# A change to a kernel

A Trainium2 kernel in Tile for eight cores. Each change is traced through the code before it is run; then its result is given, and at the end why.

## The inputs

From the reference program:

~~~python
kernel_name = 'mk_adj_resnorm_d1_adj_r2_11efc2'
_drawn_inputs = setup_float32
def setup_float32(seed: int=0):
    np.random.seed(seed)
    _w = jnp.asarray
    def _rec_inputs():
        import jax
        import jax.numpy as jnp
        _gk = jax.random.key(0)
        x = -0.0005207 + 1.001 * jax.random.normal(jax.random.fold_in(_gk, 1), (4096, 256), jnp.float32)
        _w = (1.0 + jnp.arange(4096, dtype=jnp.float32)) ** (-0.5)
        _w = _w / _w.mean()
        _pij = jnp.clip(0.00195312 * _w[:, None] * _w[None, :], 0.0, 1.0)
        _a = jax.random.uniform(jax.random.fold_in(_gk, 2), (4096, 4096)) < _pij
        _af = _a.astype(jnp.float32)
        adj = _af
        return (x, adj)
    x, adj = _rec_inputs()
    def _L0_gnn_setup():
        import jax, jax.numpy as jnp
        import numpy as np
        N = 2048
        INPUT_DIM = 256
        KEY_DIM = 64
        OUT_DIM = 256
        N_HEADS = 8
        def _xavier_normal(key, shape, gain):
            fan_in, fan_out = (shape[-2], shape[-1])
            std = gain * (2.0 / (fan_in + fan_out)) ** 0.5
            return jax.random.normal(key, shape, dtype=jnp.float32) * std
        key = jax.random.key(0)
        kx, ka, kk, kq, kv, ko = jax.random.split(key, 6)
        gain = 2.0 ** 0.5
        node_matrix = jax.random.normal(kx, (N, INPUT_DIM), dtype=jnp.float32)
        adjacency_matrix = jax.random.randint(ka, (N, N), 0, 2).astype(jnp.float32)
        Wks = _xavier_normal(kk, (N_HEADS, INPUT_DIM, KEY_DIM), gain)
        Wqs = _xavier_normal(kq, (N_HEADS, INPUT_DIM, KEY_DIM), gain)
        Wvs = _xavier_normal(kv, (N_HEADS, INPUT_DIM, KEY_DIM), gain)
        Wo = _xavier_normal(ko, (N_HEADS, KEY_DIM, OUT_DIM), gain)
        return {'node_matrix': node_matrix, 'adjacency_matrix': adjacency_matrix, 'Wks': Wks, 'Wqs': Wqs, 'Wvs': Wvs, 'Wo': Wo}
    _L0_gnn_all = _L0_gnn_setup()
    _L0_gnn_in = {k: v for k, v in _L0_gnn_all.items() if k in ('Wks', 'Wqs', 'Wvs', 'Wo')}
    del _L0_gnn_all
    return {'x': x, 'adj': adj, 'L0_gnn_Wks': _L0_gnn_in['Wks'], 'L0_gnn_Wqs': _L0_gnn_in['Wqs'], 'L0_gnn_Wvs': _L0_gnn_in['Wvs'], 'L0_gnn_Wo': _L0_gnn_in['Wo']}
def setup_float32(seed=0):
    import zlib
    import numpy as np
    out = dict(_drawn_inputs(seed))
    spreads = {}
    factors = {}
    for name, (base, spread) in spreads.items():
        noise = np.random.default_rng([zlib.crc32(name.encode()), seed]).standard_normal(out[name].shape)
        drawn = base * np.exp(spread * noise) if base else spread * noise
        out[name] = jnp.asarray(drawn.astype(out[name].dtype))
    for name, factor in factors.items():
        out[name] = (out[name] * factor).astype(out[name].dtype)
    return out
def setup_inputs():
    return {k: jnp.asarray(v).astype(jnp.bfloat16) for k, v in setup_float32(0).items()}
~~~

## The kernel

This version passes the check below.

~~~python
import ml_dtypes
import numpy as np
import concourse.bass as bass
from concourse import mybir
dt = mybir.dt
ALU = mybir.AluOpType
ACTF = mybir.ActivationFunctionType
AX = mybir.AxisListType
BF, F32, I32, U32 = dt.bfloat16, dt.float32, dt.int32, dt.uint32
BIG = 1.0e16
BLOCKS = ((0, 512, 48), (512, 1024, 40), (1536, 1024, 32), (2560, 1024, 24), (3584, 512, 16))
NCAND = sum(b[2] for b in BLOCKS)
TAKE = (11, 9, 6, 6, 0)
NEAR = (30, 24, 20, 18, 12)
NNEAR = sum(NEAR) - 32
PARTS = ((1, 0, 128), (2, 0, 128), (3, 0, 128), (0, 32, 128), (0, 0, 32))
NREST = NCAND - 32
def input_shard_spec():
    return {}
def groups_of_rows():
    deg = np.minimum(256.0 / np.sqrt(1.0 + 8.0 * np.arange(512)), 256.0) + 1.0
    tot, cnt = np.zeros(32), np.zeros((32, 4), int)
    g, k = np.zeros(512, int), np.zeros(512, int)
    for n in range(512):
        free = [l for l in range(32) if cnt[l, n % 4] < 4]
        l = min(free, key=lambda i: (tot[i] + (16 - cnt[i].sum()) * 5.0, i))
        g[n], k[n] = l, cnt[l].sum()
        cnt[l, n % 4] += 1
        tot[l] += deg[n]
    return g, k
def constants():
    bf = ml_dtypes.bfloat16
    g, k = groups_of_rows()
    n = np.arange(512)
    ind = np.zeros((128, 4, 32), np.float32)
    ind[n % 128, n // 128, g] = 2.0 ** (k + 8)
    p = np.arange(128)
    sel = np.zeros((128, 4, 2, 8, 16), np.float32)
    for t in range(4):
        for lq in range(8):
            for kk in range(16):
                sel[p % 32 == 8 * t + lq, t, kk // 8, lq, kk] = 1
    msk = np.zeros((128, 4, 32), np.float32)
    msk[p, p // 32, :] = 1
    rep = np.zeros((128, 8, 8, 16), np.float32)
    for h in range(8):
        rep[p, p // 16, h, p % 16] = -BIG
    ident = np.eye(128, dtype=np.float32)
    bits = np.zeros((128, NCAND + 33), np.int32)
    o = 0
    om = NCAND + 1
    for (start, _, cap), take in zip(BLOCKS, TAKE):
        bits[:, o : o + cap] = 0x40000000 | start // 512
        bits[:, om : om + take] = start + 8 * (p // 32)[:, None]
        o, om = o + cap, om + take
    bits[:, :NCAND] |= (p // 32 << 3)[:, None]
    bits[:, NCAND] = 1 << (p % 8)
    q = 16 * g + k
    rows = np.zeros((128, 10, 4), np.int32)
    for core in range(8):
        rows[q % 128, core, q // 128] = 8 * n + core
    for i, (t, lo, hi) in enumerate(PARTS):
        here = (q // 128 == t) & (q % 128 >= lo) & (q % 128 < hi)
        rows[q[here] % 128 - lo, 8 + i // 4, i % 4] = n[here]
    iota = np.arange(256).reshape(1, 256).astype(bf)
    places = np.broadcast_to(2.0 ** (np.arange(16, dtype=np.float32) + 8), (128, 16))
    first = np.concatenate([ind.reshape(128, -1).astype(bf), ident.astype(bf), rows.reshape(128, -1).view(bf)], 1)
    rest = np.concatenate([a.reshape(128, -1) for a in (sel, msk, rep, places)], 1).astype(bf)
    return first, rest, bits, iota
def kernel(tc, ins, outs):
    nc = tc.nc
    x, adj = ins["x"], ins["adj"]
    wk, wq, wv, wo = (ins["L0_gnn_" + n] for n in ("Wks", "Wqs", "Wvs", "Wo"))
    out = outs[0]
    c_first, c_rest, c_bits, c_iota = constants()
    d_first = nc.inline_tensor(c_first, name="c_first")
    d_rest = nc.inline_tensor(c_rest, name="c_rest")
    d_bits = nc.inline_tensor(c_bits, name="c_bits")
    d_iota = nc.inline_tensor(c_iota, name="c_iota")
    adj_n = adj[:, :].rearrange("(u p r) m -> r p u m", u=4, r=8)
    out_n = out[:, :].rearrange("(n r) d -> n (r d)", r=8)
    with tc.sbuf_pool(name="per", bufs=1) as per:
        first = per.tile([128, c_first.shape[1]], BF, name="first")
        rest = per.tile([128, c_rest.shape[1]], BF, name="rest")
        bits = per.tile([128, NCAND + 33], I32, name="bits")
        iota = per.tile([1, 256], BF, name="iota")
        nodes_q = per.tile([128, 4], I32, name="nodes_q")
        ones = per.tile([128, 32], BF, name="ones")
        eps = per.tile([128, 1], F32, name="eps")
        A = [per.tile([128, 4, cols], BF, name=f"A{b}") for b, (_, cols, _) in enumerate(BLOCKS)]
        xq = per.tile([128, 4, 256], BF, name="xq")
        GT = per.tile([128, 2, 32, 128], BF, name="GT")
        YT = per.tile([128, 2, 8, 512], BF, name="YT")
        wq_s = per.tile([128, 2, 8, 64], BF, name="wq_s")
        wk_s = per.tile([128, 2, 8, 64], BF, name="wk_s")
        wv_s = per.tile([128, 2, 8, 64], BF, name="wv_s")
        wo_s = per.tile([128, 4, 256], BF, name="wo_s")
        nc.vector.memset(ones[:], 1.0)
        nc.vector.memset(eps[:], 1e-5)
        nc.scalar.dma_start(out=first[:], in_=d_first[:, :])
        nc.scalar.dma_start(out=iota[:], in_=d_iota[:, :])
        pid = nc.partition_id()
        nc.scalar.preload_act_table_set("natural_log_exp_and_others")
        def block(b):
            start, cols, _ = BLOCKS[b]
            return nc.sync.dma_start(out=A[b][:], in_=adj_n[bass.ds(pid, 1), :, :, start : start + cols])
        for b in range(4):
            last = block(b)
        with tc.issue_after(last.ins):
            last = nc.sync.dma_start(out=bits[:], in_=d_bits[:, :])
        def later_loads():
            nc.gpsimd.memset(A[4][0:1, 0, 0:1], 0.0)
            start, cols, _ = BLOCKS[4]
            loads = [(A[4][:], adj_n[bass.ds(pid, 1), :, :, start : start + cols])]
            def weights(w, ws):
                for c in range(2):
                    loads.append((ws[:, c, :, :], w[:, c * 128 : (c + 1) * 128, :].rearrange("h d k -> d h k")))
            weights(wk, wk_s)
            weights(wq, wq_s)
            loads.append((rest[:], d_rest[:, :]))
            weights(wv, wv_s)
            loads.append((wo_s[:], wo[:, :, :].rearrange("(a b) k o -> (b k) a o", b=2)))
            before = last
            for to, of in loads:
                with tc.issue_after(before.ins):
                    before = nc.sync.dma_start(out=to, in_=of)
        ind = first[:, 0:128].rearrange("p (u l) -> p u l", u=4)
        ident = first[:, 128:256]
        rows_i = first[:, 256:336].bitcast(I32).rearrange("p (r t) -> p r t", t=4)
        sel = rest[:, 0:1024].rearrange("p (t h f) -> p t h f", t=4, h=2)
        msk = rest[:, 1024:1152].rearrange("p (s r) -> p s r", s=4)
        rep = rest[:, 1152:2176].rearrange("p (l f) -> p l f", l=8)
        bit = bits[:, NCAND : NCAND + 1]
        rows = first[:, 320:336].bitcast(U32)
        every = [per.tile([hi - lo, 8, 256], BF, name=f"every{i}") for i, (_, lo, hi) in enumerate(PARTS)]
        flags = per.tile([128, 8, 16], BF, name="flags")
        class Tail:
            def __init__(self, i, sb, pp, tag="e", bufs=1):
                t, lo, hi = PARTS[i]
                self.tag, self.bufs = tag, bufs
                self.i, self.t, self.lo, self.n, self.sb, self.pp = i, t, lo, hi - lo, sb, pp
            def heads(self):
                q = 128 * self.t + self.lo
                self.pz = self.pp.tile([128, 4, 128], F32, name="pz", tag=self.tag, bufs=self.bufs)
                for a in range(4):
                    for b in range(2):
                        for c in range(2):
                            nc.tensor.matmul(self.pz[64 * b : 64 * b + 64, a, 0 : self.n], lhsT=wv_s[:, c, 2 * a + b, :], rhs=YT[:, c, 2 * a + b, q : q + self.n], start=c == 0, stop=c == 1)
            def heads_out(self, copy=nc.scalar.copy):
                self.ZT = self.sb.tile([128, 4, 128], BF, name="ZT", bufs=2)
                copy(self.ZT[:, :, 0 : self.n], self.pz[:, :, 0 : self.n])
            def residual(self):
                self.po = self.pp.tile([128, 256], F32, name="po", tag=self.tag, bufs=self.bufs)[0 : self.n, :]
                nc.tensor.matmul(self.po, lhsT=ident[:, self.lo : self.lo + self.n], rhs=xq[:, self.t, :], start=True, stop=False)
            def outputs(self):
                for a in range(4):
                    nc.tensor.matmul(self.po, lhsT=self.ZT[:, a, 0 : self.n], rhs=wo_s[:, a, :], start=False, stop=a == 3)
            def moments(self):
                st = self.sb.tile([128, 6], F32, name="bst", bufs=2)[0 : self.n, :]
                self.mv = self.sb.tile([128, 2], F32, name="mv", bufs=2)[0 : self.n, :]
                nc.vector.bn_stats(out=st, in_=self.po)
                nc.vector.bn_aggr(out=self.mv, in_=st)
            def root(self):
                self.rs = rs = self.sb.tile([128, 2], F32, name="rs", bufs=2)[0 : self.n, :]
                nc.scalar.activation(rs[:, 0:1], self.mv[:, 1:2], ACTF.Ln, bias=eps[0 : self.n, :])
                nc.scalar.activation(rs[:, 1:2], rs[:, 0:1], ACTF.Exp, scale=-0.5)
            def center(self):
                self.ctr = self.sb.tile([128, 256], F32, name="ctr")[0 : self.n, :]
                nc.vector.tensor_scalar(self.ctr, self.po, self.mv[:, 0:1], None, ALU.subtract)
            def scaled(self):
                self.mine = self.sb.tile([128, 256], BF, name="mine", bufs=5)[0 : self.n, :]
                nc.vector.tensor_scalar(self.mine, self.ctr, self.rs[:, 1:2], None, ALU.mult)
            def norm(self):
                self.mine = self.sb.tile([128, 256], BF, name="mine", bufs=5)[0 : self.n, :]
                nc.vector.tensor_scalar(self.mine, self.po, self.mv[:, 0:1], self.rs[:, 1:2], ALU.subtract, ALU.mult)
        def send(t, cc):
            cc.remote_dma_broadcast_einops(every[t.i][:], t.mine, remote_sem=cc.sems[t.i], repeat="R p f -> S p R f")
            cc.wait_inc(cc.sems[t.i], 16, acquire=[every[t.i][:]])
        stores = []
        def store(t):
            one = nc.gpsimd.indirect_dma_start(
                out=out_n, out_offset=bass.IndirectOffsetOnAxis(ap=rows[0 : t.n, t.i : t.i + 1], axis=0), in_=every[t.i][:].rearrange("p r d -> p (r d)"), in_offset=None
            )
            for other in stores:
                tc.declare_no_dep(one.ins, other, reason="the parts hold different rows")
            stores.append(one.ins)
        group = [list(range(8))]
        with tc.sbuf_pool(name="fast", bufs=1) as fs, tc.psum_pool(name="fastp", bufs=2) as pp:
            with tc.collective(replica_groups=group, shared_outs=[flags[:]] + [e[:] for e in every], sems=6) as cc:
                full = attention(tc, x, pid, A, nodes_q, rows_i, xq, GT, YT, wq_s, wk_s, ind, ident, iota, ones, sel, msk, rep, bit, bits, flags, fs, pp, cc, Tail, send, store, later_loads)
        with tc.If(full > 0):
            dense(tc, x, A, GT, YT, ind, rest[:, 2176:2192], ident)
            with tc.sbuf_pool(name="again", bufs=1) as sb, tc.psum_pool(name="againp", bufs=2) as pp:
                parts = [Tail(i, sb, pp) for i in range(len(PARTS))]
                with tc.collective(replica_groups=group, shared_outs=[e[:] for e in every], sems=len(PARTS)) as cc:
                    for t in parts:
                        for stage in (t.heads, t.heads_out, t.residual, t.outputs, t.moments, t.root, t.norm):
                            stage()
                        send(t, cc)
                stores.clear()
                for t in parts:
                    store(t)
def attention(tc, x, pid, A, nodes_q, rows_i, xq, GT, YT, wq_s, wk_s, ind, ident, iota, ones, sel, msk, rep, bit, bits, flags, fs, pp, cc, Tail, send, store, later_loads):
    nc = tc.nc
    ovf = fs.tile([128, 8], F32, name="ovf")
    idxM = fs.tile([128, 3, 32], U32, name="idxM")
    idxS = fs.tile([128, 16], U32, name="idxS")
    B4 = fs.tile([128, 4, 192], BF, name="B4")
    Bh = [fs.tile([128, 128 * m], BF, name=f"Bh{l}") for l, m in enumerate((4, 2))]
    nc.vector.memset(Bh[0][:, 448:512], 1.0)
    nc.vector.memset(Bh[1][:, 128:192], 1.0)
    cand = fs.tile([128, NCAND], F32, name="cand")
    ki = fs.tile([128, NCAND], I32, name="ki")
    km = fs.tile([128, 32], I32, name="km")
    kr = fs.tile([128, NREST], I32, name="kr")
    Ps = [fs.tile([128, 512], BF, name=f"Pp{i}") for i in range(4)]
    for t in Ps:
        nc.vector.memset(t[:, 192:320], 0.0)
    def self_loops(b):
        start, cols, _ = BLOCKS[b]
        for u in range(4):
            lo, hi = max(start, 1024 * u), min(start + cols, 1024 * u + 1024)
            if lo < hi:
                v = A[b][:, u, lo - start : hi - start].rearrange("p (n r) -> p n r", r=8)[:, :, bass.ds(pid, 1)]
                d = slice((lo - 1024 * u) // 8, (hi - 1024 * u) // 8)
                one = nc.vector.tensor_tensor(out=v, in0=v, in1=ident[:, d].unsqueeze(2), op=ALU.max)
        return one
    for b in range(4):
        looped = self_loops(b)
        if b == 1:
            nc.vector.tensor_copy(out=nodes_q[:].unsqueeze(1), in_=rows_i[:, bass.ds(pid, 1), :])
            for t in range(4):
                gathered = nc.gpsimd.indirect_dma_start(out=xq[:, t, :], out_offset=None, in_=x[:, :], in_offset=bass.IndirectOffsetOnAxis(ap=nodes_q[:, t : t + 1].bitcast(U32), axis=0))
            with tc.issue_after(gathered.ins):
                later_loads()
    srcs, keys, offs = [], [], []
    kim = fs.tile([128, 32], I32, name="kim")
    o = om = near = far = 0
    def key(b):
        start, cols, cap = BLOCKS[b]
        n = cols // 4
        pw = pp.tile([128, 256], F32, name="pw", tag="a")
        av = A[b][:].rearrange("p u (a s e) -> p u s e a", s=4, e=8)
        io = iota[:].rearrange("p (e a) -> p e a", e=8)[:, :, 0 : n // 8]
        for s in range(4):
            nc.tensor.matmul(pw[32 * s : 32 * s + 32, 0:n], lhsT=ones[0:1, :], rhs=io, start=True, stop=False, tile_position=(0, 32 * s))
        for u in range(4):
            for s in range(4):
                keyed = nc.tensor.matmul(pw[32 * s : 32 * s + 32, 0:n], lhsT=ind[:, u, :], rhs=av[:, u, s, :, :], start=False, stop=u == 3, tile_position=(0, 32 * s))
        srcs.append(pw[:, 0:n])
        keys.append(fs.tile([128, n], F32, name=f"key{b}"))
        return keyed
    for b in range(4):
        keyed = key(b)
    for b, (_, _, cap) in enumerate(BLOCKS):
        offs.append((o, om, near, far))
        o, om, near, far = o + cap, om + TAKE[b], near + NEAR[b] - TAKE[b], far + cap - NEAR[b]
    def rounds(b, lo, hi):
        o = offs[b][0]
        for r in range(lo, hi):
            m8 = cand[:, o + 8 * r - 8 : o + 8 * r]
            if r:
                nc.vector.match_replace(out=keys[b][:], in_to_replace=m8, in_values=srcs[b], imm_value=-1.0)
                srcs[b] = keys[b][:]
            nc.vector.max(out=cand[:, o + 8 * r : o + 8 * r + 8], in_=srcs[b])
    def take(b, dst, at, lo, hi, copy):
        o = offs[b][0]
        copy(ki[:, o + lo : o + hi], cand[:, o + lo : o + hi])
        nc.vector.scalar_tensor_tensor(dst[:, at : at + hi - lo], ki[:, o + lo : o + hi], 5, bits[:, o + lo : o + hi], ALU.logical_shift_left, ALU.bitwise_or)
    def close(b, copy):
        rounds(b, -(-TAKE[b] // 8), -(-NEAR[b] // 8))
        take(b, kr, offs[b][2], TAKE[b], NEAR[b], copy)
    for b in range(4):
        rounds(b, 0, -(-TAKE[b] // 8))
        o, om = offs[b][0:2]
        (nc.scalar.copy if b < 3 else nc.vector.tensor_copy)(kim[:, om : om + TAKE[b]], cand[:, o : o + TAKE[b]])
        if b < 2:
            close(b, nc.scalar.copy)
    m1 = fs.tile([128, 32], I32, name="m1")
    m2 = fs.tile([128, 32], I32, name="m2")
    nc.vector.tensor_scalar(m1[:], kim[:], 5, 7, ALU.logical_shift_right, ALU.bitwise_and)
    nc.vector.tensor_scalar(m2[:], kim[:], 31, 5, ALU.bitwise_and, ALU.logical_shift_left)
    nc.vector.tensor_tensor(out=m1[:], in0=m1[:], in1=bits[:, NCAND + 1 :], op=ALU.add)
    nc.vector.tensor_tensor(out=m1[:], in0=m1[:], in1=m2[:], op=ALU.add)
    listed = nc.vector.transpose(out=idxM[:, 0, :], in_=m1[:].bitcast(U32))
    with tc.issue_after(looped.ins):
        close(2, nc.vector.tensor_copy)
    with tc.issue_after(listed.ins):
        self_loops(4)
        close(3, nc.vector.tensor_copy)
    with tc.issue_after(keyed.ins):
        key4 = key(4)
    close(4, nc.vector.tensor_copy)
    for b in range(4):
        o, om = offs[b][0:2]
        nc.vector.scalar_tensor_tensor(km[:, om : om + TAKE[b]], kim[:, om : om + TAKE[b]], 5, bits[:, o : o + TAKE[b]], ALU.logical_shift_left, ALU.bitwise_or)
    kn = fs.tile([128, NNEAR], F32, name="kn")
    sq = fs.tile([128, 32], F32, name="sq")
    sp = fs.tile([32, 64], I32, name="sp")
    krf, spf = kr[:].bitcast(F32), sp[:].bitcast(F32)
    src = krf[:, 0:NNEAR]
    for r in range(4):
        nc.vector.max(out=sq[:, 8 * r : 8 * r + 8], in_=src)
        if r < 3:
            nc.vector.match_replace(out=kn[:], in_to_replace=sq[:, 8 * r : 8 * r + 8], in_values=src, imm_value=0.0)
            src = kn[:]
    c3 = fs.tile([32, 4, 24], F32, name="c3")
    for s in range(4):
        nc.vector.tensor_copy(c3[:, s, :], sq[32 * s : 32 * s + 32, 8:32])
    c3v = c3[:].rearrange("p s r -> p (s r)")
    nc.vector.memset(c3v[0:1, :], 0.0)
    for q in range(4):
        nc.vector.max(out=spf[:, 32 + 8 * q : 40 + 8 * q], in_=c3v)
        nc.vector.tensor_copy(spf[:, 8 * q : 8 * q + 8], sq[32 * q : 32 * q + 32, 0:8])
        nc.vector.match_replace(out=c3v, in_to_replace=spf[:, 32 + 8 * q : 40 + 8 * q], in_values=c3v, imm_value=0.0)
    st = fs.tile([32, 2, 32], U32, name="st")
    nodes(nc, fs, sp[:], 32, 64, "s", st[:])
    stv = st[:].rearrange("p a (x y) -> p a x y", y=2)
    for par in range(2):
        for hi in range(2):
            d = 64 * par + 32 * hi
            spilled = nc.vector.tensor_copy(out=idxS[d : d + 32, :], in_=stv[:, hi, :, par])
    def gather(idx, name, bufs):
        t = fs.tile([128, 256], BF, name=name, bufs=bufs)
        nc.gpsimd.indirect_dma_start(out=t[:], out_offset=None, in_=x[:, :], in_offset=bass.IndirectOffsetOnAxis(ap=idx, axis=0))
        return t
    pairs = [4, 5, 6, 7, 8, 9, 10, 11, 12, 13, 14, 15, 1, 2, 3]
    members = {pr: [2 * pr, 2 * pr + 1] for pr in pairs}
    xm, xs = {}, {}
    def main_rows(prs):
        for pr in prs:
            for l in members[pr]:
                xm[l] = gather(idxM[:, 0, l : l + 1], "xm", 30)
    def spill_rows(prs):
        for pr in prs:
            xs[pr] = gather(idxS[:, pr : pr + 1], "xs", 15)
    class Pair:
        def __init__(self, pr):
            self.pr, self.gs = pr, members[pr]
        def gather(self):
            main_rows([self.pr])
            spill_rows([self.pr])
        def rows(self):
            self.pt = pp.tile([128, 2, 3, 128], BF, name="ptx", tag="a")
            for c in range(2):
                for l in self.gs:
                    nc.tensor.transpose(self.pt[:, c, 2 * (l % 2), :], xm[l][:, c * 128 : c * 128 + 128], ident)
                nc.tensor.transpose(self.pt[:, c, 1, :], xs[self.pr][:, c * 128 : c * 128 + 128], ident)
        def rows_out(self, copy=nc.scalar.copy):
            self.XT = fs.tile([128, 2, 3, 128], BF, name="XT", bufs=4)
            copy(self.XT[:], self.pt[:])
        def scores(self):
            XTv = self.XT[:].rearrange("p c b r -> p c (b r)").rearrange("p c (g r) -> p c g r", g=2)
            self.ps = ps = pp.tile([128, 2, 192], F32, name="ps", tag="b")
            for l in self.gs:
                i = l % 2
                nc.tensor.matmul(ps[:, i, :], lhsT=GT[:, 0, l, :], rhs=XTv[:, 0, i, :], start=True, stop=False)
                m, q = (64, 0) if i else (0, 128)
                nc.tensor.matmul(ps[:, i, m : m + 128], lhsT=rep[:, l % 8, :], rhs=B4[:, l // 8, 0:128], start=False, stop=False, skip_group_check=True)
                nc.tensor.matmul(ps[:, i, q : q + 64], lhsT=rep[:, l % 8, :], rhs=B4[:, l // 8, 128:192], start=False, stop=False, skip_group_check=True)
                nc.tensor.matmul(ps[:, i, :], lhsT=GT[:, 1, l, :], rhs=XTv[:, 1, i, :], start=False, stop=True)
        def top(self):
            self.nm = fs.tile([128, 2], F32, name="nm", bufs=4)
            nc.vector.tensor_reduce(out=self.nm[:], in_=self.ps[:], axis=AX.X, op=ALU.max, negate=True)
        def exps(self):
            self.Pw = Ps[self.pr % 4]
            self.P = [self.Pw[:, 0:192], self.Pw[:, 320:512]]
            self.sm = fs.tile([128, 2], F32, name="sm", bufs=4)
            for l in self.gs:
                i = l % 2
                nc.scalar.activation(self.P[i], self.ps[:, i, :], ACTF.Exp, bias=self.nm[:, i : i + 1], accum_out=self.sm[:, i : i + 1])
        def recip(self):
            nc.vector.reciprocal(self.sm[:], self.sm[:])
        def scale(self, copy=nc.vector.tensor_copy):
            P, sm = self.P, self.sm
            for l in self.gs:
                i = l % 2
                if copy == nc.scalar.copy:
                    nc.scalar.mul(P[i], P[i], sm[:, i : i + 1])
                else:
                    nc.vector.tensor_scalar(P[i], P[i], sm[:, i : i + 1], None, ALU.mult)
        def turn(self):
            self.pt = pp.tile([128, 4, 128], BF, name="ptp", tag="c", bufs=1)
            for i in range(4):
                nc.tensor.transpose(self.pt[:, i, :], self.Pw[:, 128 * i : 128 * i + 128], ident)
        def turn_out(self, copy=nc.vector.tensor_copy):
            self.PT = fs.tile([128, 4, 128], BF, name="PT", bufs=3)
            copy(self.PT[:], self.pt[:])
        def sums(self):
            self.py = pp.tile([128, 2, 2, 128], F32, name="py", tag="d", bufs=2)
            for l in self.gs:
                i = l % 2
                for c in range(2):
                    nc.tensor.matmul(self.py[:, i, c, :], lhsT=xm[l][:, c * 128 : c * 128 + 128], rhs=self.PT[:, 3 * i, :], start=True, stop=False)
                    nc.tensor.matmul(self.py[:, i, c, :], lhsT=xs[self.pr][:, c * 128 : c * 128 + 128], rhs=self.PT[:, 1 + i, :], start=False, stop=True)
        def sums_out(self, copy):
            dst = YT[:, :, :, 32 * self.pr + 16 * 0:32 * self.pr + 32].rearrange("p c h (g k) -> p (c h) g k", k=16)
            src = self.py[:].rearrange("p g c (h k) -> p (c h) g k", k=16)
            copy(dst, src)
    class Heavy:
        def __init__(self, l):
            self.l, self.n, self.B, self.XT = l, (4, 2)[l], Bh[l], [None, None]
            self.half = [None, None]
        def gather(self):
            if not self.l:
                spill_rows([0])
            self.xg = [gather(idxM[:, i, self.l : self.l + 1], f"xg{self.l}{i}", 1) for i in range(self.n - 1)] + [xs[0]]
        def rows(self):
            self.pt = pp.tile([128, 2, 4, 128], BF, name="ptx0", tag="a")
            for c in range(2):
                for i in range(self.n):
                    nc.tensor.transpose(self.pt[:, c, i, :], self.xg[i][:, c * 128 : c * 128 + 128], ident)
        def half_rows(self, copy, c):
            self.half[c] = pp.tile([128, 4, 128], BF, name=f"ptx0{c}", tag="a")
            for i in range(self.n):
                nc.tensor.transpose(self.half[c][:, i, :], self.xg[i][:, c * 128 : c * 128 + 128], ident)
        def rows_out(self, copy, c):
            xt = fs.tile([128, 4, 128], BF, name=f"XT{self.l}{c}", bufs=1)
            copy(xt[:, 0 : self.n, :], self.half[c][:, 0 : self.n, :])
            self.XT[c] = xt
        def all_rows_out(self, copy):
            xt = fs.tile([128, 2, 4, 128], BF, name=f"XT{self.l}", bufs=1)
            copy(xt[:, :, 0 : self.n, :], self.pt[:, :, 0 : self.n, :])
            self.XT = [xt[:, 0], xt[:, 1]]
        def scores(self):
            w = 128 * self.n
            self.pw = pp.tile([128, 512], F32, name="ps0", tag="b")
            self.ps = self.pw[:, 0:w]
            for c in range(2):
                nc.tensor.matmul(self.ps, lhsT=GT[:, c, self.l, :], rhs=self.XT[c][:, 0 : self.n, :], start=c == 0, stop=False)
            nc.tensor.matmul(self.ps, lhsT=rep[:, self.l, :], rhs=self.B[:], start=False, stop=True)
        def top(self):
            self.nm = fs.tile([128, 1], F32, name="nm0", bufs=2)
            nc.vector.tensor_reduce(out=self.nm[:], in_=self.ps, axis=AX.X, op=ALU.max, negate=True)
        def exps(self):
            self.sm = fs.tile([128, 1], F32, name="sm0", bufs=2)
            self.Pw = fs.tile([128, 512], BF, name="P0", bufs=2)
            self.P = self.Pw[:, 0 : 128 * self.n]
            nc.scalar.activation(self.P, self.ps, ACTF.Exp, bias=self.nm[:], accum_out=self.sm[:])
        def recip(self):
            nc.vector.reciprocal(self.sm[:], self.sm[:])
        def scale(self, copy):
            if copy == nc.scalar.copy:
                nc.scalar.mul(self.P, self.P, self.sm[:])
            else:
                nc.vector.tensor_scalar(self.P, self.P, self.sm[:], None, ALU.mult)
        def turn(self):
            self.pt = pp.tile([128, 4, 128], BF, name="ptp0", tag="a")
            for i in range(self.n):
                nc.tensor.transpose(self.pt[:, i, :], self.P[:, 128 * i : 128 * i + 128], ident)
        def turn_out(self, copy):
            self.PT = fs.tile([128, 4, 128], BF, name="PT0", bufs=2)
            copy(self.PT[:, 0 : self.n, :], self.pt[:, 0 : self.n, :])
        def sums(self):
            self.py = pp.tile([128, 2, 128], F32, name="py0", tag="d", bufs=2)
            for c in range(2):
                for i in range(self.n):
                    nc.tensor.matmul(self.py[:, c, :], lhsT=self.xg[i][:, c * 128 : c * 128 + 128], rhs=self.PT[:, i, :], start=i == 0, stop=i == self.n - 1)
        def sums_out(self, copy):
            copy(YT[:, :, :, 16 * self.l : 16 * self.l + 16].rearrange("p c h k -> p (c h) k"), self.py[:].rearrange("p c (h k) -> p (c h) k", k=16))
    with tc.issue_after(spilled.ins):
        pb = pp.tile([128, 4, 128], F32, name="pb", tag="c", bufs=1)
        spread(nc, fs, km[:], 128, 32, sel, msk, pb, "m")
        unset(nc, fs, pb[:], bit, B4[:, :, 0:128], [128, 4, 128], "m")
        pb = pp.tile([128, 4, 64], F32, name="pb2", tag="c", bufs=1)
        spread(nc, fs, sp[:], 32, 64, sel, None, pb, "s")
        masked = unset(nc, fs, pb[:], bit, B4[:, :, 128:192], [128, 4, 64], "s")
    wkT = fs.tile([128, 4, 2, 128], BF, name="wkT")
    xqT = fs.tile([128, 2, 512], BF, name="xqT")
    QT = fs.tile([128, 4, 512], BF, name="QT")
    turn = [0]
    def bank(shape, dtype):
        turn[0] += 1
        return pp.tile(shape, dtype, name="pre", tag="bdbde"[turn[0] % 5], bufs=(2, 2, 2, 2, 1)[turn[0] % 5])
    def queries(t):
        pq = bank([128, 4, 128], F32)
        for a in range(4):
            for c in range(2):
                nc.tensor.matmul(pq[:, a, :], lhsT=wq_s[:, c, 2 * a : 2 * a + 2, :].rearrange("p a b -> p (a b)"), rhs=xqT[:, c, 128 * t : 128 * t + 128], start=c == 0, stop=c == 1)
        nc.scalar.mul(QT[:, :, 128 * t : 128 * t + 128], pq[:], 0.125)
    def g_part(t, i, pg):
        last = g_sums(t, i, pg)
        g_out(t, i, pg)
        return last
    def g_sums(t, i, pg):
        c, odd = i // 2, i % 2
        d = 64 * odd
        for j in range(4):
            last = nc.tensor.matmul(pg[:, j, :], lhsT=wkT[d : d + 64, j, c, :], rhs=QT[d : d + 64, j, 128 * t : 128 * t + 128], start=True, stop=True)
        return last
    def g_out(t, i, pg):
        c, odd = i // 2, i % 2
        nc.scalar.copy(GT[:, c, 8 * t : 8 * t + 8, :].rearrange("p l (j o k) -> p o j l k", o=2, k=16)[:, odd, :, :, :], pg[:].rearrange("p h (l k) -> p h l k", k=16))
    def gs(t):
        for i in range(4):
            last = g_part(t, i, bank([128, 4, 128], F32))
        return last
    with tc.issue_after(keyed.ins):
        for c in range(2):
            pt = bank([128, 4, 128], BF)
            for a in range(4):
                nc.tensor.transpose(pt[:, a, :], wk_s[:, c, 2 * a : 2 * a + 2, :].rearrange("p a b -> p (a b)"), ident)
            nc.scalar.copy(wkT[:, :, c, :], pt[:])
        for c in range(2):
            pt = bank([128, 4, 128], BF)
            for t in range(4):
                nc.tensor.transpose(pt[:, t, :], xq[:, t, 128 * c : 128 * c + 128], ident)
            nc.scalar.copy(xqT[:, c, :], pt[:].rearrange("p t q -> p (t q)"))
    with tc.issue_after(key4.ins):
        queries(1)
        queries(2)
        gs(1)
        queries(0)
        queries(3)
        gs(2)
        ready = gs(3)
    srt = fs.tile([128, 72], I32, name="srt")
    srtf = srt[:].bitcast(F32)
    flag = fs.tile([128, 16], BF, name="flag")
    kw = fs.tile([128, NREST], F32, name="kw")
    lim = float(np.array([0x40000000 | 1 << 13], np.int32).view(np.float32)[0])
    def lists():
        for r in range(3, 6):
            for b in range(3):
                if -(-NEAR[b] // 8) <= r < BLOCKS[b][2] // 8:
                    o = offs[b][0] + 8 * r
                    nc.vector.match_replace(out=keys[b][:], in_to_replace=cand[:, o - 8 : o], in_values=keys[b][:], imm_value=-1.0)
                    yield
                    nc.vector.max(out=cand[:, o : o + 8], in_=keys[b][:])
                    yield
        nc.scalar.copy(ki[:], cand[:])
        yield
        for b in range(5):
            o, to = offs[b][0], NNEAR + offs[b][3]
            lo, hi = NEAR[b], BLOCKS[b][2]
            nc.vector.scalar_tensor_tensor(kr[:, to : to + hi - lo], ki[:, o + lo : o + hi], 5, bits[:, o + lo : o + hi], ALU.logical_shift_left, ALU.bitwise_or)
        yield
        nc.vector.match_replace(out=kw[:], in_to_replace=sq[:, 0:8], in_values=krf, imm_value=0.0)
        yield
        for r in range(9):
            m8 = srtf[:, 8 * r : 8 * r + 8]
            nc.vector.max(out=m8, in_=kw[:])
            yield
            if r < 8:
                nc.vector.match_replace(out=kw[:], in_to_replace=m8, in_values=kw[:], imm_value=0.0)
                yield
        nodes(nc, fs, srt[:, 0:64], 128, 64, "x", idxM[:, 1:3, :])
        yield
    def base_masks():
        for l, o in enumerate((384, 192)):
            nc.scalar.copy(Bh[l][:, 0:128], B4[:, 0, 0:128])
            nc.scalar.copy(Bh[l][:, o : o + 64], B4[:, 0, 128:192])
    def masks():
        ws = []
        for i in range(2):
            w = fs.tile([128, 2, 128], BF, name=f"wx{i}")
            wb = fs.tile([128, 2, 32], I32, name=f"wbx{i}")
            ws.append(w)
            for j in range(2):
                nc.vector.tensor_scalar(wb[:, j, :], srt[:, 32 * i : 32 * i + 32], 13 + 8 * j, 255, ALU.logical_shift_right, ALU.bitwise_and)
            yield
            for j in range(2):
                nc.vector.tensor_tensor(out=w[:, j, :].rearrange("p (s r) -> p s r", s=4), in0=wb[:, j, :].unsqueeze(1).to_broadcast([128, 4, 32]), in1=msk, op=ALU.mult)
            yield
        pb = pp.tile([128, 2, 128], F32, name="pb3", tag="c", bufs=1)
        for i in range(2):
            for j in range(2):
                nc.tensor.matmul(pb[:, i, :], lhsT=sel[:, 0, j, :], rhs=ws[i][:, j, :], start=j == 0, stop=j == 1)
        yield
        ua = fs.tile([128, 2, 128], I32, name="uax")
        nc.scalar.copy(ua[:], pb[:])
        yield
        nc.vector.tensor_scalar(ua[:], ua[:], bit, None, ALU.bitwise_and)
        yield
        nc.vector.tensor_scalar(Bh[0][:, 128:384].rearrange("p (a b) -> p a b", a=2), ua[:], 0.0, None, ALU.is_equal)
        yield
    left = fs.tile([128, 4], F32, name="left")
    def overflow():
        nc.vector.memset(ovf[:], 0.0)
        for b in range(4):
            o = offs[b][0] + BLOCKS[b][2]
            nc.vector.tensor_scalar(ovf[:, b : b + 1], cand[:, o - 1 : o], 256.0, None, ALU.is_ge)
            yield
        nc.vector.match_replace(out=keys[4][:], in_to_replace=cand[:, NCAND - 8 :], in_values=keys[4][:], imm_value=-1.0)
        yield
        nc.vector.tensor_reduce(out=left[:, 1:2], in_=krf[:, NNEAR:], axis=AX.X, op=ALU.max)
        nc.vector.tensor_reduce(out=left[:, 0:1], in_=keys[4][:], axis=AX.X, op=ALU.max)
        yield
        nc.vector.match_replace(out=kn[:], in_to_replace=sq[:, 24:32], in_values=kn[:], imm_value=0.0)
        nc.vector.tensor_reduce(out=left[0:32, 3:4], in_=c3v, axis=AX.X, op=ALU.max)
        yield
        nc.vector.tensor_scalar(ovf[:, 4:5], left[:, 0:1], 256.0, None, ALU.is_ge)
        nc.vector.tensor_reduce(out=left[:, 2:3], in_=kn[:], axis=AX.X, op=ALU.max)
        yield
        nc.vector.tensor_scalar(ovf[0:32, 7:8], left[0:32, 3:4], lim, None, ALU.is_ge)
        nc.vector.tensor_tensor(out=left[:, 1:2], in0=left[:, 1:2], in1=left[:, 2:3], op=ALU.max)
        yield
        nc.vector.tensor_scalar(ovf[:, 5:6], srtf[:, 64:65], lim, None, ALU.is_ge)
        nc.vector.tensor_scalar(ovf[:, 6:7], left[:, 1:2], lim, None, ALU.is_ge)
        yield
        nc.vector.memset(flag[:], 0.0)
        for s in range(4):
            nc.vector.memset(ovf[32 * s : 32 * s + 1, 6:7], 0.0)
        yield
        nc.vector.tensor_reduce(out=flag[:, 0:1], in_=ovf[:], axis=AX.X, op=ALU.max)
        yield
    def background():
        yield from lists()
        yield from masks()
        yield from overflow()
    E = mybir.EngineType
    with tc.manual_schedule(engines={E.PE, E.Activation, E.DVE, E.Pool}):
        items = [Pair(pr) for pr in pairs] + [Heavy(0), Heavy(1)]
        parts = [Tail(i, fs, pp) for i in range(3)] + [Tail(3, fs, pp, "b", 2), Tail(4, fs, pp, "a", 2)]
        behind = background()
        def work(count):
            for _ in range(count):
                next(behind, None)
        main_rows(pairs[0:5])
        spill_rows(pairs[0:5])
        for a in items[5:15]:
            a.gather()
        pg = {}
        stages = dict(T="rows", X="rows_out", S="scores", M="top", E="exps", R="recip", C="scale", U="turn", Q="turn_out", Y="sums", Z="sums_out")
        tail_stages = dict(h="heads", x="residual", o="outputs", z="heads_out", b="moments", r="root", c="center", n="norm")
        order = """
            G4 T0 K4 G5 l1 X0' T1 l2 H0 l3 S0 l4 X1' l5 T2 K5 l6 M0 S1 X2' l7 l8 E0 T4 M1 G6 l9 E1 T3 R0 l10 C0 S2 X4 l11 X3' l12 U0 T5 R1 M2 K6 S3 l13 E2 Q0 C1
            G7 M3 X5' U1 S4 R2 l14 Q1' C2 l15 E3 M4 T6 U2 l16 X6 Y0 E4 R3 l17 S5 Q2 Z0' R4 Y1 C3 K7 l18 Y2 M5 Z1' l19 U3 E5 T7 l20 C4 S6 Q3 Z2' R5 l21 Y3 X7' M6
            U4 l22 Z3' C5 S7 Q4 E6 l23 T8 M7 Y4 X8' l24 R6 U5 l25 C6 h1 Z4' l26 Q5 S8 z1' l27 l28 U6 E7 M8 x1 o1 Q6 E8 T9 R7 C7 Y6 b1 X9' Y5 l29 R8 C8 U7 r1 S9
            l30 Q7' l31 Z6' T10 X10' Y7 M9 n1 s1 t1 U8 Z5' S10 l32 E9 Z7 M10 Q8' h2 R9 l33 E10 T11 C9 z2 X11' U9 Y8 R10 C10 Q9' S11 m1 Z8' m2 U10 M11 x2 o2 Q10'
            T12 E11 b2 m3 X12 Y9 m4 R11 S12 C11 Z9' m5 U11 m6 M12 Q11' T13 m7 Y10 E12 X13 m8 r2 m9 S13 R12 Z10' C12 m10 m11 U12 M13 Y11 Q12' w1 T14 E13 w2 Y12 X14
            Z11' w3 S14 R13 C13 U13 M14 Q13' n2 s2 t2 E14 Y13 w4 w5 Ta15 R14 Tb15 C14 Xa15' h3 w6 Xb15 Z13' w7 f T16 Z12 z3' U14 S15 X16 Q14' Y14 M15 x3 S16 Z14
            E15 o3 M16 R15 h4 b3 v1 E16 C15 R16 z4' x4 U15 C16 r3 o4 Q15 n3 U16 Y15 Q16' b4 Y16 v2 Z15 r4 x5 Z16' h5 n4 v3 z5' o5 b5 c5 r5 n5 s3 s4 t3 s5 t4 t5
        """
        for word in order.split():
            copy = nc.scalar.copy if word[-1] == "'" else nc.vector.tensor_copy
            a, j = word[0], word[1:].strip("'")
            if word == "f":
                work(100)
                cc.remote_dma_broadcast_einops(flags[:], flag[:], remote_sem=cc.sems[5], repeat="R p f -> S p R f")
                cc.wait_inc(cc.sems[5], 16, acquire=[flags[:]])
            elif word == "v1":
                fr = fs.tile([128, 1], BF, name="fr")
                nc.vector.tensor_reduce(out=fr[:], in_=flags[:, :, 0], axis=AX.X, op=ALU.max)
            elif word == "v2":
                pov = pp.tile([1, 1], F32, name="pov", tag="c", bufs=1)
                nc.tensor.matmul(pov[:], lhsT=fr[:], rhs=ones[:, 0:1], start=True, stop=True)
            elif word == "v3":
                ovi = fs.tile([1, 1], I32, name="ovi")
                nc.vector.tensor_copy(out=ovi[:], in_=pov[:])
            elif word == "H0":
                base_masks()
            elif a == "G":
                pg[j] = pp.tile([128, 4, 128], F32, name="pg", tag="e", bufs=1)
                g_sums(0, int(j) - 4, pg[j])
            elif a == "K":
                g_out(0, int(j) - 4, pg[j])
            elif word == "l1":
                with tc.issue_after(masked.ins):
                    work(1)
            elif word == "T0":
                with tc.issue_after(ready.ins):
                    items[0].rows()
            elif a in "lmw":
                work(1)
                if word == "l31":
                    for heavy in items[15:]:
                        heavy.gather()
            elif a == "s":
                send(parts[int(j) - 1], cc)
            elif a == "t":
                store(parts[int(j) - 1])
            elif a == "z":
                parts[int(j) - 1].heads_out(copy)
            elif word == "n5":
                parts[4].scaled()
            elif a in tail_stages:
                getattr(parts[int(j) - 1], tail_stages[a])()
            elif j[0] in "ab":
                (items[15].rows_out if a == "X" else items[15].half_rows)(copy, "ab".index(j[0]))
            elif word.startswith("X16"):
                items[16].all_rows_out(copy)
            elif a in "XQZC":
                getattr(items[int(j)], stages[a])(copy)
            elif a in stages:
                getattr(items[int(j)], stages[a])()
    return nc.values_load(ovi[0:1, 0:1], min_val=0, max_val=128)
def nodes(nc, pool, keys, p, n, tag, dst):
    t1 = pool.tile([p, n], I32, name="t1" + tag)
    t2 = pool.tile([p, n], I32, name="t2" + tag)
    t3 = pool.tile([p, n], I32, name="t3" + tag)
    nc.vector.tensor_scalar(t1[:], keys, 7, 9, ALU.bitwise_and, ALU.logical_shift_left)
    nc.vector.tensor_scalar(t2[:], keys, 10, 7, ALU.logical_shift_right, ALU.bitwise_and)
    nc.vector.scalar_tensor_tensor(t3[:], keys, 0x3F8, t2[:], ALU.bitwise_and, ALU.bitwise_or)
    nc.vector.tensor_tensor(out=t1[:], in0=t1[:], in1=t3[:], op=ALU.add)
    nc.vector.transpose(out=dst.rearrange("p a l -> p (a l)"), in_=t1[:].bitcast(U32))
def spread(nc, pool, keys, p, n, sel, msk, dst, tag, ts=(0, 1, 2, 3)):
    wb = pool.tile([p, 2, n], I32, name="wb" + tag, bufs=2)
    nc.vector.tensor_scalar(wb[:, 0, :], keys, 13, 255, ALU.logical_shift_right, ALU.bitwise_and)
    nc.vector.tensor_scalar(wb[:, 1, :], keys, 21, 255, ALU.logical_shift_right, ALU.bitwise_and)
    if msk is None:
        w = pool.tile([p, 2, n], BF, name="w" + tag)
        nc.vector.tensor_copy(out=w[:], in_=wb[:])
    else:
        w = pool.tile([p, 2, 4 * n], BF, name="w" + tag, bufs=2)
        for i in range(2):
            nc.vector.tensor_tensor(
                out=w[:, i, :].rearrange("p (s r) -> p s r", s=4),
                in0=wb[:, i, :].unsqueeze(1).to_broadcast([p, 4, n]),
                in1=msk,
                op=ALU.mult,
            )
    for j, t in enumerate(ts):
        for i in range(2):
            nc.tensor.matmul(dst[:, j, :], lhsT=sel[0:p, t, i, :], rhs=w[:, i, :], start=i == 0, stop=i == 1)
def unset(nc, pool, src, bit, dst, shape, tag):
    a = pool.tile(shape, I32, name="ua" + tag)
    nc.scalar.copy(a[:], src)
    nc.vector.tensor_scalar(a[:], a[:], bit, None, ALU.bitwise_and)
    return nc.vector.tensor_scalar(dst, a[:], 0.0, None, ALU.is_equal)
def dense(tc, x, A, GT, YT, ind, places, ident):
    nc = tc.nc
    with tc.sbuf_pool(name="dn", bufs=1) as dn, tc.psum_pool(name="dnp", bufs=2) as pp:
        X = dn.tile([128, 32, 256], BF, name="X")
        XT = dn.tile([128, 2, 4096], BF, name="dXT")
        nc.sync.dma_start(out=X[:], in_=x[:, :].rearrange("(c p) d -> p c d", p=128))
        perm = dn.tile([128, 4, 512], BF, name="perm")
        nc.vector.tensor_tensor(
            out=perm[:].rearrange("p u (l k) -> p (u l) k", k=16),
            in0=ind.rearrange("p u l -> p (u l)").unsqueeze(2).to_broadcast([128, 128, 16]),
            in1=places.unsqueeze(1).to_broadcast([128, 128, 16]),
            op=ALU.is_equal,
        )
        for a in A:
            nc.vector.tensor_scalar(a[:], a[:], -1.0, None, ALU.add)
        for half in range(2):
            for b in range(8):
                pt = pp.tile([128, 4, 128], BF, name="dpt")
                for i in range(4):
                    nc.tensor.transpose(pt[:, i, :], X[:, 4 * b + i, half * 128 : half * 128 + 128], ident)
                nc.vector.tensor_copy(out=XT[:, half, 512 * b : 512 * b + 512], in_=pt[:].rearrange("p a b -> p (a b)"))
        S = dn.tile([128, 4096], F32, name="dS")
        P = dn.tile([128, 4096], BF, name="dP")
        PT = dn.tile([128, 32, 128], BF, name="dPT")
        R = dn.tile([128, 4, 8, 16], BF, name="dR")
        mx8 = dn.tile([128, 8], F32, name="mx8")
        nm = dn.tile([128, 1], F32, name="dnm")
        sm = dn.tile([128, 1], F32, name="dsm")
        with tc.For_i(0, 32, 1) as l:
            sl = perm[:].rearrange("p u (l k) -> p u l k", k=16)[:, :, bass.ds(l, 1), :]
            for u in range(4):
                nc.vector.tensor_scalar(R[:, u, :, :], sl[:, u, :, :].to_broadcast([128, 8, 16]), BIG, None, ALU.mult)
            for b in range(8):
                a, o = next((A[i], 512 * b - s) for i, (s, w, _) in enumerate(BLOCKS) if s <= 512 * b < s + w)
                ps = pp.tile([128, 512], F32, name="dps")
                for c in range(2):
                    nc.tensor.matmul(ps[:], lhsT=GT[:, c, bass.ds(l, 1), :].rearrange("p a f -> p (a f)"), rhs=XT[:, c, 512 * b : 512 * b + 512], start=c == 0, stop=False)
                for u in range(4):
                    nc.tensor.matmul(ps[:], lhsT=R[:, u, :, :].rearrange("p h k -> p (h k)"), rhs=a[:, u, o : o + 512], start=False, stop=u == 3)
                nc.scalar.copy(S[:, 512 * b : 512 * b + 512], ps[:])
                nc.vector.reduce_max(out=mx8[:, b : b + 1], in_=ps[:], axis=AX.X)
            nc.vector.tensor_reduce(out=nm[:], in_=mx8[:], axis=AX.X, op=ALU.max, negate=True)
            nc.scalar.activation(P[:], S[:], ACTF.Exp, bias=nm[:], accum_out=sm[:])
            nc.vector.reciprocal(sm[:], sm[:])
            nc.vector.tensor_scalar(P[:], P[:], sm[:], None, ALU.mult)
            for b in range(8):
                pt = pp.tile([128, 4, 128], BF, name="dpt")
                for i in range(4):
                    nc.tensor.transpose(pt[:, i, :], P[:, (4 * b + i) * 128 : (4 * b + i + 1) * 128], ident)
                nc.vector.tensor_copy(out=PT[:, 4 * b : 4 * b + 4, :], in_=pt[:])
            py = pp.tile([128, 2, 128], F32, name="dpy")
            for c in range(2):
                for b in range(32):
                    nc.tensor.matmul(py[:, c, :], lhsT=X[:, b, c * 128 : c * 128 + 128], rhs=PT[:, b, :], start=b == 0, stop=b == 31)
            for c in range(2):
                nc.vector.tensor_copy(
                    out=YT[:, c, :, :].rearrange("p h (l k) -> p h l k", k=16)[:, :, bass.ds(l, 1), :],
                    in_=py[:, c, :].rearrange("p (h l k) -> p h l k", l=1, k=16),
                )
~~~

## The check

Each version is built for the chip and then run in the instruction-level simulator with its race detector on. The run must end, and the outputs must be finite and agree with the reference within bounds. A version can fail by a data race, a semaphore race, a deadlock, NaN or inf, wrong values, a read of memory that it has not written, or a refusal by the build. The simulator fills memory that was never written with NaN and refuses most reads of bytes that still belong to an earlier tile. Tile gives a tile its slot at its first write; tiles of one tag take their slots in the order in which the code first writes them, while other ready work may be reordered; a deadlock over slots is found when the kernel is built.

## Change 1, to the kernel above

~~~diff
--- before.py
+++ after.py
@@ -330,7 +330,8 @@
     def main_rows(prs):
         for pr in prs:
             for l in members[pr]:
-                xm[l] = gather(idxM[:, 0, l : l + 1], "xm", 30)
+                if l not in xm:
+                    xm[l] = gather(idxM[:, 0, l : l + 1], "xm", 30)
     def spill_rows(prs):
         for pr in prs:
             xs[pr] = gather(idxS[:, pr : pr + 1], "xs", 15)
@@ -617,6 +618,7 @@
             for _ in range(count):
                 next(behind, None)
         main_rows(pairs[0:5])
+        xm[members[pairs[5]][0]] = gather(idxM[:, 0, members[pairs[5]][0] : members[pairs[5]][0] + 1], "xm", 30)
         spill_rows(pairs[0:5])
         for a in items[5:15]:
             a.gather()
@@ -624,13 +626,13 @@
         stages = dict(T="rows", X="rows_out", S="scores", M="top", E="exps", R="recip", C="scale", U="turn", Q="turn_out", Y="sums", Z="sums_out")
         tail_stages = dict(h="heads", x="residual", o="outputs", z="heads_out", b="moments", r="root", c="center", n="norm")
         order = """
-            G4 T0 K4 G5 l1 X0' T1 l2 H0 l3 S0 l4 X1' l5 T2 K5 l6 M0 S1 X2' l7 l8 E0 T4 M1 G6 l9 E1 T3 R0 l10 C0 S2 X4 l11 X3' l12 U0 T5 R1 M2 K6 S3 l13 E2 Q0 C1
-            G7 M3 X5' U1 S4 R2 l14 Q1' C2 l15 E3 M4 T6 U2 l16 X6 Y0 E4 R3 l17 S5 Q2 Z0' R4 Y1 C3 K7 l18 Y2 M5 Z1' l19 U3 E5 T7 l20 C4 S6 Q3 Z2' R5 l21 Y3 X7' M6
-            U4 l22 Z3' C5 S7 Q4 E6 l23 T8 M7 Y4 X8' l24 R6 U5 l25 C6 h1 Z4' l26 Q5 S8 z1' l27 l28 U6 E7 M8 x1 o1 Q6 E8 T9 R7 C7 Y6 b1 X9' Y5 l29 R8 C8 U7 r1 S9
-            l30 Q7' l31 Z6' T10 X10' Y7 M9 n1 s1 t1 U8 Z5' S10 l32 E9 Z7 M10 Q8' h2 R9 l33 E10 T11 C9 z2 X11' U9 Y8 R10 C10 Q9' S11 m1 Z8' m2 U10 M11 x2 o2 Q10'
-            T12 E11 b2 m3 X12 Y9 m4 R11 S12 C11 Z9' m5 U11 m6 M12 Q11' T13 m7 Y10 E12 X13 m8 r2 m9 S13 R12 Z10' C12 m10 m11 U12 M13 Y11 Q12' w1 T14 E13 w2 Y12 X14
-            Z11' w3 S14 R13 C13 U13 M14 Q13' n2 s2 t2 E14 Y13 w4 w5 Ta15 R14 Tb15 C14 Xa15' h3 w6 Xb15 Z13' w7 f T16 Z12 z3' U14 S15 X16 Q14' Y14 M15 x3 S16 Z14
-            E15 o3 M16 R15 h4 b3 v1 E16 C15 R16 z4' x4 U15 C16 r3 o4 Q15 n3 U16 Y15 Q16' b4 Y16 v2 Z15 r4 x5 Z16' h5 n4 v3 z5' o5 b5 c5 r5 n5 s3 s4 t3 s5 t4 t5
+            G4 K4 T0 l1 G5 l2 X0' T1 l3 K5 l4 S0 H0 l5 l6 G6 X1' l7 T2 M0 l8 S1 E0 X2 l9 K6 T3 R0 l10 M1 l11 S2 X3' C0 l12 T5 E1 M2 U0 l13 T4 E2 R1 l14 G7 X5 S3
+            X4' l15 C1 S5 R2 Q0' l16 M3 K7 T6 l17 M5 U1 E3 Y0 l18 Q1 X6' l19 S4 C2 E5 l20 U2 R3 M4 Y1 Q2 Z0' S6 l21 E4 C3 T7 l22 M6 U3 Z1' Y2 R5 R4 Q3 E6 C4 Y3
+            l23 Z2' X7 U4 T8 Z3' l24 Q4 S7 l25 X8' R6 C5 Y4 l26 C6' M7 U5 S8 Q5 Z4' l27 E7 U6 l28 T9 M8 h1 l29 X9' R7 Q6 Y5 l30 z1' C7 S9 l31 E8 x1 o1 Z5' R8 U7
+            M9 T10 Q7' C8 Y6 b1 E9 X10 U8 Y7 Q8' R9 l32 S10 C9 r1 Z6' l33 T11 M10 Z7' U9 n1 s1 E10 Y8 X11 h2 Q9' R10 m1 C10 S11 z2' m2 U10 Z8' M11 x2 T12 Q10' o2
+            E11 X12 m3 b2 Y10 m4 R11 S12 C11' m5 m6 Z10' M12 U11 T13 r2 m7 Q11' m8 Y9 m9 E12 m10 m11 Y11 X13 w1 Z11' S13 n2 s2 t1 Z9' R12 w2 C12' M13 T14 h3 E13
+            X14 U12 w3 z3' S14 w4 w5 R13 Q12 x3 C13' o3 w6 M14 b3 E14 U13 Y12 Q13 r3 R14 Ta15 C14 Tb15 Xa15' Y13 w7 f t2 Xb15 Z12' n3 U14 S15 Z13' Q14 T16 M15 Y14
+            X16' E15 Z14 S16 M16 v1 h4 R15 E16 C15 z4' U15 v2 R16 x4 C16' o4 Q15 U16 Y15 Q16 v3 b4 Y16 Z15' Z16' r4 h5 x5 n4 z5' o5 b5 c5 r5 n5 s3 t3 s4 s5 t4 t5
         """
         for word in order.split():
             copy = nc.scalar.copy if word[-1] == "'" else nc.vector.tensor_copy
~~~

### Trace

1. The hunks, in order.
- Hunk 1: `main_rows` gets `if l not in xm:`. Touches tag `xm` (30 slots) and `idxM[:, 0, l]`.
- Hunk 2: one early `gather` into `xm[members[pairs[5]][0]]`, tag `xm`, on the Pool queue between `main_rows(pairs[0:5])` and `spill_rows(pairs[0:5])`.
- Hunk 3: a new `order`. Touches PSUM tags a(2), b(2), c(1), d(2), e(1), buffers `Ps`, `XT`, `PT`, `sm`, `nm`, the send/store order, and adds quoted C words (`C6'`, `C11'`, `C12'`, `C13'`, `C16'`).

2. Gathers. `pairs[5]` is 9 and `members[9]` is [18, 19], so the early gather fills `xm[18]` from `idxM[:, 0, 18:19]`. `items[5].gather()` then skips 18 and gathers 19. Total `xm` tiles: 10 + 1 + 1 + 18 = 30, in 30 slots, so no slot is reused. `idxM[:, 0, :]` is written by `listed`, as for the first ten. Each key is filled once, before any T word.

3. Tag `xs` has 15 slots but 16 tiles: pair gathers plus `spill_rows([0])` at `l31`. The 16th takes the slot of `xs[4]`, read by T0 and Y0. Both stand well before `l31` (Y0 just before `l18`). Closed.

4. Does `l31` still follow the spill list? `lists()` yields 5×2 = 10, then 3, then 9+8 = 17, then 1 after `nodes`: 31. The new order has l1 to l31 in sequence, so the 31st `work(1)` writes `idxM[:, 1:3, :]` just before `heavy.gather()`. The next counts are l32, l33, m1, m2 (mask weights), m3 (`pb3`), m4 (its copy), m5, m6 (write of `Bh[0]`). w1 to w7 and the `work(100)` of `f` finish `overflow()`, before `flag` is sent.

5. Tag a: T writes, X reads. Order: T0 T1 T2 T3 T5 T4 T6 T7 ... T14 Ta15 Tb15 T16 U15 U16 h5 x5.
- T2 needs X0 and T3 needs X1; both precede.
- T5 needs X2, T4 needs X3; both precede. The swap gives T6 the slot of T5, so it needs X5 (end of line 1), and T7 needs X4' (start of line 2): fine.
- T8 to T14 need X6 to X12, each earlier. Ta15 needs X13 and Tb15 needs X14.
- T16 needs Xa15', U15 needs Xb15, U16 needs X16', h5 needs Q15, x5 needs Q16. All earlier.

6. Tag b: S order S0 S1 S2 S3 S5 S4 S6 ... S3 needs E1, S5 needs E2, S4 needs E3, S6 needs E5 (`C2 E5 l20`), S7 needs E4 (`l21 E4`), then S8 needs E6 through S16 needs E14. h4 needs E15 and x4 needs E16; `S16 M16 v1 h4 R15 E16` has E15 ahead of S16, and x4 after E16. The M reads of each bank also come before its E.

7. Tag c with one slot: U1 after Q0', U2 after Q1, U3 after Q2, U4 after Q3, U5 after Q4, U6 after Q5, U7 after Q6, U8 after Q7', U9 after Q8', U10 after Q9'. `Q10' o2 E11 X12 m3` frees it for `pb3`; m4 reads it before U11. U12 to U14 follow Q11' to Q13, and v2 follows Q14. No wait points forward.

8. Tag d: Y order has Y8 Y10 Y9 Y11 Y12. Is a slot then short? Y10 needs Z7' (present), Y9 needs Z8' (present), Y11 needs Y10's reader Z10' (`m6 Z10'`), Y12 needs Z11', Y13 needs Z9' (`t1 Z9'`), Y14 needs Z12', Y15 needs Z13', Y16 needs Z14. All earlier. Y10 follows Q10' and Y9 follows Q9'.

9. Tag e: G5 after K4, G6 after K5, G7 after K6, h1 after K7. x1 after z1', h2 after n1, x2 after z2', h3 after n2, x3 after z3'. K7 completes `GT` for l 0 to 7 before S12 reads it.

10. `Ps[self.pr % 4]` is a fixed buffer; a wrong trace order would overwrite unread data. Slot 0: items 0, 4, 8; slot 1: 1, 5, 9, 12; slot 2: 2, 6, 10, 13; slot 3: 3, 7, 11, 14. E5 comes before E4 now. E5 follows U1 and E4 follows U0. E6 follows U2, E7 U3, E8 U4, E9 U5, E10 U6, E11 U7, E12 U9, E13 U10, E14 U11. Every R lies between its E and C, and every C before its U (R5 R4, C4, C5, R6 before C6').

11. Rotating SBUF tiles.
- `XT` (4): X5 needs S0, X4 needs S1, X6 S2, X7 S3, X8 S5, X9 S4, met.
- `PT` (3): Q3 needs Y0; Q11' needs Y8; Q12 needs Y10; Q13 needs Y9, which stands at `m8 Y9 m9`.
- `sm` (4): E5 needs C0, E4 C1, E8 C4, E9 C5. `ZT`, `mv`, `rs` (2): z3' after o1, r3 after n1, r5 after n3.

12. Do tails read `YT` before it is written? Part 0 covers l 8 to 15, items 0 to 3: Z0' to Z3' before h1. Part 1, items 4 to 7: Z4' to Z7' before h2. Part 2, items 8 to 11: Z8', Z10', Z11', Z9' before h3. Part 3, items 12 to 14: Z12', Z13', Z14 before h4. Part 4: `Z15' Z16'` before h5. Closed.

13. Quoted C words take a branch not used before: `nc.scalar.mul(P[i], P[i], sm[:, i : i + 1])`. The operand is an fp32 [128,1] tile in SBUF, input and output bf16 in SBUF. The Trainium skill's ScalarE page gives scale as an immediate or a per-partition pointer operand, so the hardware form exists. Whether the wrapper takes a tensor there is not printed; the branch was evidently written for it. The result is the same product. If the bound-method comparison failed, the vector branch would run and be right too.

14. H0 moves behind S0. It copies into `Bh[0][:, 0:128]`, `[:, 384:448]` and `Bh[1]` columns 0:128 and 192:256, disjoint from m6's 128:384; the first reader is S15. Fine.

15. Sends and stores. The send order stays s1 s2 f s3 s4 s5, each on its own `cc.sems[i]`. t1 moves behind s2, t2 behind f, and t3 ahead of s4. Could t3 hold Pool while peers wait? Every core has issued s3 before t3, and no part-2 arrival depends on s4. v1 waits on flags; f needs only w7 and the remaining work, all before v1. v3 follows v2, and `ovi` is read after. No cycle, and no increment shared by two waits.

16. Every word 0 to 16 of each stage, the tails 1 to 5, G/K 4 to 7 and v1 to v3 appears once. Each slot and operand is satisfied by an earlier word, so a linear order exists and no cycle over slots forms. The riskiest new access is the ScalarE scaling by `sm`, closed by the pointer-scale form and by R standing before C; next is E5 ahead of E4, closed by U1 standing before E5. The forecast is a pass, with a small doubt over the untried `nc.scalar.mul` operand.

Verdict before the run: it passes the check (chance of passing: 88 in 100).

### Result

The version passed the check.

## Why change 1 passed

A near version read memory that it had not written, or went out of bounds:

~~~text
concourse.bass_interp.WorkerFailure: Worker process crashed during simulation: 1 (exit code 1), 2 (exit code 1), 3 (exit code 1), 4 (exit code 1), 5 (exit code 1), 6 (exit code 1), 7 (exit code 1), 8 (exit code 1)
Worker 1 raised RuntimeError: Attempt to read data for sbuf tensor flags_138 (id: 30) accessed memory that's uninitialized
(The other workers' errors are in this exception's `raised`, and on stderr.)
~~~

From that version to this one:

~~~diff
--- before.py
+++ after.py
@@ -632,6 +632,6 @@
             M9 T10 Q7' C8 Y6 b1 E9 X10 U8 Y7 Q8' R9 l32 S10 C9 r1 Z6' l33 T11 M10 Z7' U9 n1 s1 E10 Y8 X11 h2 Q9' R10 m1 C10 S11 z2' m2 U10 Z8' M11 x2 T12 Q10' o2
             E11 X12 m3 b2 Y10 m4 R11 S12 C11' m5 m6 Z10' M12 U11 T13 r2 m7 Q11' m8 Y9 m9 E12 m10 m11 Y11 X13 w1 Z11' S13 n2 s2 t1 Z9' R12 w2 C12' M13 T14 h3 E13
-            X14 U12 w3 z3' S14 w4 w5 R13 Q12 x3 C13' o3 w6 M14 b3 v1 E14 U13 Y12 Q13 r3 R14 Ta15 C14 Tb15 Xa15' Y13 w7 f t2 Xb15 Z12' n3 U14 S15 Z13' Q14 T16 M15
-            Y14 X16' E15 Z14 S16 M16 h4 R15 E16 C15 z4' U15 R16 x4 C16' o4 Q15 U16 Y15 Q16 b4 Y16 v2 Z15' Z16' r4 h5 x5 n4 v3 z5' o5 b5 c5 r5 n5 s3 t3 s4 s5 t4 t5
+            X14 U12 w3 z3' S14 w4 w5 R13 Q12 x3 C13' o3 w6 M14 b3 E14 U13 Y12 Q13 r3 R14 Ta15 C14 Tb15 Xa15' Y13 w7 f t2 Xb15 Z12' n3 U14 S15 Z13' Q14 T16 M15 Y14
+            X16' E15 Z14 S16 M16 v1 h4 R15 E16 C15 z4' U15 v2 R16 x4 C16' o4 Q15 U16 Y15 Q16 v3 b4 Y16 Z15' Z16' r4 h5 x5 n4 z5' o5 b5 c5 r5 n5 s3 t3 s4 s5 t4 t5
         """
         for word in order.split():
~~~

The pass holds because the new `order` keeps the flag exchange in the order `f`, `v1`, `v2`, `v3`. `flags` has no local writer apart from what `f` brings: the broadcast of `flag` into `flags`, followed by `cc.wait_inc(cc.sems[5], 16, acquire=[flags[:]])`. That call executes nothing. It makes this core's later accesses to `flags` wait for the count of 16, from eight senders adding 2 each. A read written ahead of it gains no wait.

In this version `f` stands after `w7`, and `v1` stands after `M16`, so the `tensor_reduce` over `flags[:, :, 0]` is a later read and is held.

The near version placed `v1` after `b3`, ahead of `E14` and so ahead of `w7 f`. Its reduce read a buffer nothing had written, which is the message: "sbuf tensor flags_138 ... accessed memory that's uninitialized". The differing lines move `v1`, `v2` and `v3`; the message names `flags`, and only `v1` reads it, so that move is the cause.

The reordered stages hold because each reused slot's last reader is an earlier word. The deciding rule, that `acquire=` binds only later reads and writes, comes from the settled semantics of `wait_inc`; the message confirms the failing buffer.

On a chip. No chip run of this version is shown, and a pass in the simulator leaves that open.

The trace in hindsight. The forecast was right. Step 15 decided it: "f needs only w7 and the remaining work, all before v1" is the order that the near version broke; its `v3` still followed its `v2`. Step 13 quotes only the pairs' branch: `C16'` takes `nc.scalar.mul(self.P, self.P, self.sm[:])` in `Heavy`. The recounts agree: 30 `xm` tiles in 30 slots, 31 list yields, 16 `xs` tiles in 15 slots.

Step 13 rested on an unprinted wrapper for `nc.scalar.mul` with a [128,1] operand; the run settles that this form builds and computes well enough. Step 16 ranked that scaling and `E5` ahead of `E4` as riskiest, although the near run shows that the place of `v1` was the tighter constraint.

To carry over. When a hand-written schedule string is reordered, check that every read of a buffer filled by a remote broadcast comes, in program order, after the `wait_inc` that lists it in `acquire=`, as well as checking slot reuse.
